# A change to a kernel

A Trainium2 kernel in raw Bass. Each change is traced through the code before it is run; then its result is given, and at the end why.

## The inputs

From the reference program:

~~~python
kernel_name = 'mk_macaron_d2_jaxref_r8_f7df9a'
~~~

The reference program's inputs, by name, type and shape:

~~~text
L0_attn_x: float32 [2, 1024, 256]
L0_attn_ln1_g: float32 [256]
L0_attn_ln1_b: float32 [256]
L0_attn_ln2_g: float32 [256]
L0_attn_ln2_b: float32 [256]
L0_attn_tm_decay: float32 [256]
L0_attn_tm_first: float32 [256]
L0_attn_tm_mk: float32 [1, 1, 256]
L0_attn_tm_mv: float32 [1, 1, 256]
L0_attn_tm_mr: float32 [1, 1, 256]
L0_attn_Wk: float32 [256, 256]
L0_attn_Wv: float32 [256, 256]
L0_attn_Wr: float32 [256, 256]
L0_attn_Wo: float32 [256, 256]
L0_attn_cm_mk: float32 [1, 1, 256]
L0_attn_cm_mr: float32 [1, 1, 256]
L0_attn_Wkey: float32 [1024, 256]
L0_attn_Wval: float32 [256, 1024]
L0_attn_Wcr: float32 [256, 256]
L0_ffn_gate_w: float32 [256, 8]
L0_ffn_w_gate: float32 [8, 256, 176]
L0_ffn_w_up: float32 [8, 256, 176]
L0_ffn_w_down: float32 [8, 176, 256]
L0_ffn_sw_gate: float32 [256, 352]
L0_ffn_sw_up: float32 [256, 352]
L0_ffn_sw_down: float32 [352, 256]
L1_attn_W_in: float32 [768, 256]
L1_attn_b_in: float32 [768]
L1_attn_W_out: float32 [256, 256]
L1_attn_b_out: float32 [256]
L1_ffn_gate_w: float32 [256, 32]
L1_ffn_wg: float32 [32, 256, 96]
L1_ffn_wu: float32 [32, 256, 96]
L1_ffn_wd: float32 [32, 96, 256]
L1_ffn_sg: float32 [256, 192]
L1_ffn_su: float32 [256, 192]
L1_ffn_sd: float32 [192, 256]
~~~

## The kernel

This version passes the check below. Parts that the changes do not touch are left out, as marked.

~~~python
from contextlib import ExitStack
import concourse.bass as bass
from concourse import mybir
F32 = mybir.dt.float32
F32R = mybir.dt.float32r
ACT = mybir.ActivationFunctionType
ALU = mybir.AluOpType
AX = mybir.AxisListType
P = 128
D = 256
KD = D // P
BATCH, SEQ = 2, 1024
NTOK = BATCH * SEQ
BT = 512
NB = NTOK // BT
QB = SEQ // BT
NT = BT // P
EPS = 1e-5
CW = 3 * D
PW = 2 * D
SLOT = 2 * CW
class Ffn:
    def __init__(self, experts, top, width, shared, first_slot, nslots):
        self.E, self.K = experts, top
        self.per = P // experts
        self.routed = width // self.per
        self.shared = -(-shared // P)
        self.C = self.routed + self.shared
        self.slot = [(first_slot + c) % nslots for c in range(self.C)]
NSLOTS = 26
L0 = Ffn(8, 2, 176, 352, 0, NSLOTS)
L1 = Ffn(32, 6, 96, 192, L0.C, NSLOTS)
assert L1.C == NSLOTS
A0_PIECES = 13
A0_HID = 8
# ... lines 36 to 43 left out
VEC = ["ln1_g", "ln1_b", "ln2_g", "ln2_b", "tm_first", "tm_mk", "tm_mv", "tm_mr", "cm_mk", "cm_mr", "b_out"]
VCOL = {n: KD * i for i, n in enumerate(VEC)}
BIN = KD * len(VEC)
NV = BIN + 8
ROUTE0, ROUTE1 = 9, 9
LN_STEPS = 3
A0_STEPS, A1_STEPS = 21, 13
JOBS = 2 * NB
B_ITEMS = L0.C + A0_HID
def program(nc, x_in, w0, w1, wa0, wa1, gate0, gate1, vecs, cs, ident_in, out):
    place = [32 * -(-nc.sbuf_base // 32)]
    def sb(name, shape, dt, at=None):
        size = 4
        for n in shape[1:]:
            size *= n
        if at is None:
            at = place[0]
            place[0] += 32 * -(-size // 32)
        return nc.alloc_sbuf_tensor_at(name, shape, dt, offset=at)
    with ExitStack() as ctx:
        def sem(name):
            return ctx.enter_context(nc.semaphore(name))
        wbyte = place[0]
        W = sb("W", [P, NSLOTS * SLOT], F32R)
        X = sb("X", [P, NB, KD, BT], F32)
        XN = sb("XN", [P, 4, KD, BT], F32R)
        Cn = sb("Cn", [P, KD, BT], F32)
        tm_at = place[0]
        Tm = sb("Tm", [P, KD, BT], F32)
        sum_hi = sb("sum_hi", [P, BT], F32R)
        sum_lo = sb("sum_lo", [P, BT], F32R, tm_at + 4 * BT)
        S = sb("S", [P, 2, BT], F32)
        HL = sb("HL", [P, 2, 2, BT], F32R)
        rsd = sb("rsd", [P, 2, NT], F32)
        CB = sb("CB", [P, BT], F32)
        stage_at = place[0]
        stage = sb("stage", [P, 3 * CW], F32)
        ident = sb("ident", [P, P], F32)
        ones = sb("ones", [P, P], F32R)
# ... lines 83 to 89 left out
        apart = sb("apart", [P, QB, KD], F32)
        Acol = sb("Acol", [P, KD], F32)
# ... lines 92 to 94 left out
        XA = sb("XA", [P, KD, BT], F32, at0)
        Hb = sb("Hb", [P, KD, BT + 2], F32, at0 + 4096)
        OP = sb("OP", [P, 2, KD, BT], F32R, at0 + 4096 + 4 * KD * (BT + 2) + 16)
        M = sb("M", [P, KD, BT], F32, stage_at)
        Dl = sb("Dl", [P, KD, BT], F32, stage_at + 4096)
        QQ = sb("QQ", [P, QB, KD, BT], F32, at1)
        XR = sb("XR", [P, QB, KD, BT], F32, at1 + 8192)
        CS = sb("CS", [P, 2, BT], F32, at1 + 16384)
        KK = sb("KK", [P, KD, BT], F32, at1 + 20480)
        ps = ctx.enter_context(nc.psum_tensor("ps", [P, 8, BT], F32))
        YB, GB, AUX = 0, 2, 6
        def chunk_w(f, c, what, part, k):
            a = f.slot[c] * SLOT + part * CW + {"gate": 0, "up": D, "down": 2 * D}[what] + k * P
            return W[:, a:a + P]
        def piece_w(at, i, part, a):
            a = at + i * 2 * PW + part * PW + a
            return W[:, a:a + P]
        def col(name, k):
            return vec[:, VCOL[name] + k:VCOL[name] + k + 1]
        def bcol(m):
            return vec[:, BIN + m:BIN + m + 1]
        def xblock(b):
            return X[:, bass.ds(b, 1)].rearrange("p a k t -> p (a k) t")
        def xn(b, part):
            return XN[:, bass.ds((b % 2) * 2 + part, 1)].rearrange("p a k t -> p (a k) t")
        def both(row):
            return row.unsqueeze(1).broadcast_to([P, KD, BT])
# ... lines 122 to 128 left out
        x_ready = sem("x_ready")
# ... lines 130 to 146 left out
        lnj = Ln("lnj")
# ... lines 148 to 178 left out
        class Attn1Sems:
            def __init__(self, name):
                self.v = sem(name + "_v")
                self.kvq = sem(name + "_kvq")
                self.rot = sem(name + "_rot")
                self.k2 = sem(name + "_k2")
                self.ksq = sem(name + "_ksq")
                self.ksum = sem(name + "_ksum")
# ... lines 187 to 195 left out
        F0, F1, A0, A1 = FfnSems("f0"), FfnSems("f1"), Attn0Sems("a0"), Attn1Sems("a1")
        order1b = [0, 1] + list(range(A1_SLOT0 + A1_EVICTED, L1.C)) + list(range(A1_SLOT0, A1_SLOT0 + A1_EVICTED))
        order0, order1a = list(range(L0.C)), list(range(L1.C))
        LAST0 = (JOBS - 1) * L0.C + NB * A0_HID
# ... lines 200 to 261 left out
        def _(pe):
            mm = nc.tensor.matmul
            def product(dst, terms):
                passes = [(l[0], r[0]) for l, r in terms] + [(l[1], r[0]) for l, r in terms] + [(l[0], r[1]) for l, r in terms]
                for n, (l, r) in enumerate(passes):
                    last = mm(dst, l, r, start=(n == 0), stop=(n == len(passes) - 1))
                return last
            def ln_mean(L, r):
                pe.wait_ge(L.sum_ready, r + 1)
                mm(ps[:, AUX + 1, :], ones[:, :], sum_hi[:, :], start=True, stop=False)
                mm(ps[:, AUX + 1, :], ones[:, :], sum_lo[:, :], start=False, stop=True).then_inc(L.stat, 1)
            def ln_squares(L, r):
                pe.wait_ge(L.sq, r + 1)
                for t in range(NT):
                    for k in range(KD):
                        last = mm(ps[:, AUX, t:t + 1], Tm[:, k, t * P:(t + 1) * P], ones[:, 0:1].bitcast(F32), start=(k == 0), stop=(k == KD - 1))
                last.then_inc(L.stat, 1)
            def ln_spread(L, r):
                pe.wait_ge(L.diag, r + 1)
                mm(ps[:, AUX + 1, :], ones[:, :].bitcast(F32), Tm[:, 0, :], start=True, stop=True).then_inc(L.stat, 1)
# ... lines 282 to 315 left out
            def slot(f, fs, w_of, n, t, r, xr, after, attention=None, final=None):
                C = f.C
                def down(i):
                    c = w_of[1][i]
                    pe.wait_ge(fs.lo, t + i + 1)
                    for part_w, part_h in ((0, 0), (1, 0), (0, 1)):
                        for m in range(KD):
                            last = mm(ps[:, YB + m, :], chunk_w(f, c, "down", part_w, m), HL[:, part_h, i % 2, :],
                                      start=(i == 0 and part_w == part_h), stop=(i == C - 1 and part_h == 1))
                    last.then_inc(fs.down, 1)
                for i in range(1, C):
                    up(f, fs, w_of, n, i, r)
                    if i == 2:
                        pe.wait_ge(fs.rep, n + 1)
                        for tile in range(NT):
                            last = nc.tensor.transpose(ps[:, AUX, tile * P:(tile + 1) * P],
                                                       Cn[:, 0, tile * P:(tile + 1) * P], ident[:, :])
                        last.then_inc(fs.turned, 1)
                    if attention:
                        attention(i)
                    elif i == 5:
                        pe.wait_ge(fs.cb, n + 1)
                        ln_mean(lnj, r + 1)
                    elif i == 7:
                        ln_squares(lnj, r + 1)
                    elif i == 9:
                        ln_spread(lnj, r + 1)
                    if i == 3:
                        pe.wait_ge(x_ready, xr)
                        if final:
                            pe.wait_ge(out_copied, n - NB + 1)
                    if i >= 3:
                        down(i - 3)
                down(C - 3)
                down(C - 2)
                if attention:
                    attention("ahead of the last product")
                    down(C - 1)
                    attention("channel mixing")
                else:
                    if after:
                        after()
                    down(C - 1)
                if final:
                    pe.wait_ge(x_ready, xr + 1)
                    for tile in range(NT):
                        for k in range(KD):
                            a = (tile % 2) * D + k * P
                            last = nc.tensor.transpose(ps[:, YB + tile // 2, a:a + P], Tm[:, k, tile * P:(tile + 1) * P], ident[:, :])
                    last.then_inc(out_turned, 1)
            def attn0(ph, fs, n, t, r, xr, after):
# ... lines 367 to 383 left out
                def down(h):
                    pe.wait_ge(fs.lo, t + L0.C + h + 1)
                    for part_w, part_h in ((0, 0), (1, 0), (0, 1)):
                        for m in range(KD):
                            last = mm(ps[:, YB + m, :], piece_w(A0_AT, 5 + h, part_w, D + m * P), HL[:, part_h, h % 2, :],
                                      start=(h == 0 and part_w == part_h), stop=(h == A0_HID - 1 and part_h == 1))
                    last.then_inc(fs.down, 1)
                def do(i):
                    if i == 2:
                        ln_mean(lni, 2 * b)
                    if i == 3:
                        pe.wait_ge(fs.cb, n + 1)
                        ln_squares(lni, 2 * b)
                    if i == 5:
                        pe.wait_ge(lni.diag, 2 * b + 1)
                        mm(ps[:, AUX, :], ones[:, :].bitcast(F32), Tm[:, 0, :], start=True, stop=True)
                        mm(ps[:, AUX + 1, :], ones[:, :].bitcast(F32), Tm[:, 1, :], start=True, stop=True).then_inc(lni.stat, 1)
                    if i == 8:
                        pe.wait_ge(w_ready, piece_of[("a0", A0_PIECES - 1)] + 1)
                        project(0, 0, mixed0)
                    if i == 9:
                        pe.wait_ge(ph.ww, b + 1)
                        project(2, 1, mixed1)
                    if i == 10:
                        pe.wait_ge(ph.sig, b + 1)
                        project(1, 2, mixed0)
                    if i == 12:
                        project(3, 3, mixed1)
                    if i == 13:
                        ln_mean(lni, 2 * b + 1)
                    if i == "ahead of the last product":
                        ln_squares(lni, 2 * b + 1)
                    if i == "channel mixing":
                        ln_spread(lni, 2 * b + 1)
                        pe.wait_ge(ph.mix_lo, b * 6 + 5)
                        for h in range(A0_HID):
                            hidden(h)
                            if h == 2:
                                project(4, 5, mixed1)
                                pe.wait_ge(x_ready, xr + 1)
                            if h == 3:
                                pe.wait_ge(ph.sr, b + 1)
                                ln_mean(lnj, r + 1)
                            if h == 5:
                                ln_squares(lnj, r + 1)
                            if h == 6:
                                ln_spread(lnj, r + 1)
                            if h >= 2:
                                down(h - 2)
                        down(A0_HID - 2)
                        after()
                        down(A0_HID - 1)
                return do
            def attn1(ph):
                with pe.Fori(0, BATCH) as s:
                    for q in range(QB):
                        b = s * QB + q
                        r = JOBS + NB + b
                        if q == 0:
                            pe.wait_ge(w_ready, piece_of[("a1", A1_PIECES - 1)] + 1)
                        pe.wait_ge(lnj.xn, r + 1)
                        op = [(XN[:, 2 * (q % 2), k, :], XN[:, 2 * (q % 2) + 1, k, :]) for k in range(KD)]
                        for m, bank in enumerate((2, 3, 4, 5, 0, 1, 2, 3)):
                            if m == 0 and q == 0:
                                pe.wait_ge(x_ready, 5 * NB + b)
                            if m == 0 and q == 1:
                                pe.wait_ge(ph.q, b)
                                pe.wait_ge(ph.q2, b)
                            if m == 6:
                                pe.wait_ge(ph.rot, b + 1)
                            product(ps[:, bank, :],
                                    [((piece_w(A1_AT, m // 2, 0, k * D + (m % 2) * P), piece_w(A1_AT, m // 2, 1, k * D + (m % 2) * P)), op[k])
                                     for k in range(KD)]).then_inc(ph.kvq, 1)
                        pe.wait_ge(ph.ksum, b + 1)
                        mm(ps[:, AUX, :], ones[:, :], sum_hi[:, :], start=True, stop=False)
                        mm(ps[:, AUX, :], ones[:, :], sum_lo[:, :], start=False, stop=True).then_inc(ph.kstat, 1)
                        ln_mean(lnj, r + 1)
                        ln_squares(lnj, r + 1)
                        ln_spread(lnj, r + 1)
                    for q in range(QB):
                        b = s * QB + q
                        pe.wait_ge(ph.mix_lo, b + 1)
                        if q == 1:
                            pe.wait_ge(x_ready, 5 * NB + b)
                        for m in range(KD):
                            last = product(ps[:, YB + m, :],
                                           [((piece_w(A1_AT, 4, 0, k * D + m * P), piece_w(A1_AT, 4, 1, k * D + m * P)),
                                             (HL[:, 0, k, :], HL[:, 1, k, :])) for k in range(KD)])
                        last.then_inc(ph.y, 1)
# ... lines 473 to 494 left out
        def _(act):
            fn = nc.scalar.activation
            def ln_sq(L, r):
                act.wait_ge(L.centred, r + 1)
                fn(Tm[:, :, :], Cn[:, :, :], ACT.Square).then_inc(L.sq, 1)
            def ln_std(L, r):
                act.wait_ge(L.stat, 3 * r + 2)
                fn(rsd[:, 0, :], ps[:, AUX, 0:NT], ACT.Sqrt, bias=epsv[:, :]).then_inc(L.std, 1)
            def ln_xh(r, par):
                act.wait_ge(lnj.xnf, r + 1)
                fn(idle[:, 1:2], epsv[:, :], ACT.Copy)
                fn(xn(par, 0), Cn[:, :, :], ACT.Copy).then_inc(lnj.xh, 1)
            act.sem_inc(out_copied, 1)
            act.wait_ge(consts_ready, 1)
# ... lines 509 to 511 left out
            def copy_out(b):
                act.wait_ge(out_turned, b + 1)
                act.wait_ge(out_free, b + 1)
                fn(stage[:, 0:NT * D], ps[:, YB:YB + 2, :], ACT.Copy).then_inc(out_copied, 1)
            def slot(f, fs, n, t, r, attention=None, final=False):
                C = f.C
                scores = Cn[:, 1, 0:NT * (f.E + 8)].rearrange("p (t e) -> p t e", t=NT)
                if f is L0:
                    act.wait_ge(fs.zed, n + 1)
                    fn(scores[:, :, 0:f.E], scores[:, :, 0:f.E], ACT.Exp).then_inc(fs.score, 1)
                else:
                    act.wait_ge(fs.logits, n + 1)
                    fn(scores[:, :, 0:f.E], ps[:, AUX + 1, 0:NT * f.E].rearrange("p (t e) -> p t e", t=NT),
                       ACT.Sigmoid).then_inc(fs.score, 1)
                def turned():
                    act.wait_ge(fs.turned, n + 1)
                    fn(CB[:, :], ps[:, AUX, :], ACT.Copy).then_inc(fs.cb, 1)
                def lead_hidden(i):
                    if i < f.shared:
                        act.wait_ge(fs.prod, n * C + i + 1)
                    else:
                        act.wait_ge(fs.gated, n * f.routed + i - f.shared + 1)
                    hidden_hi(fs, t + i, i % 2)
                for i in range(C):
                    silu(fs, t + i, i % 2)
                    if i == 2:
                        turned()
                    if i > 0:
                        lead_hidden(i - 1)
                    if attention:
                        attention(i)
                    elif i == 5:
                        ln_sq(lnj, r + 1)
                    elif i == 7:
                        ln_std(lnj, r + 1)
                    elif i == 10:
                        ln_xh(r + 1, r + 1)
                lead_hidden(C - 1)
                if attention:
                    attention(C)
                if final:
                    copy_out(n - NB)
            def silu(fs, t, half):
                act.wait_ge(fs.gu, t + 1)
                if not isinstance(t, int) or t > 1:
                    act.wait_ge(fs.lo, t - 1)
                fn(S[:, half, :], ps[:, GB + 2 * half, :], ACT.Silu).then_inc(fs.silu, 1)
            def hidden_hi(fs, t, half):
                if not isinstance(t, int) or t > 1:
                    act.wait_ge(fs.down, t - 1)
                fn(HL[:, 0, half, :], S[:, half, :], ACT.Copy).then_inc(fs.hi, 1)
            def attn0(ph, fs, n, t, r):
                b = n - 1
                def lead(i, buf):
                    act.wait_ge(ph.mixed, b * 6 + i + 1)
                    if buf:
                        fn(idle[:, 1:2], epsv[:, :], ACT.Copy)
                    fn(OP[:, 0] if buf == 0 else xn(r + 1, 0), M[:, :, :], ACT.Copy).then_inc(ph.mix_hi, 1)
                def do(i):
                    if i == 2:
                        ln_sq(lni, 2 * b)
                    if i == 3:
                        ln_std(lni, 2 * b)
                        act.wait_ge(ph.v2, b + 1)
                        fn(small[:, 1, :], small[:, 0, :], ACT.Sqrt, bias=epsv[:, :]).then_inc(ph.std2, 1)
                    if i == 6:
                        lead(0, 0)
                    if i == 7:
                        lead(1, 1)
                    if i == 8:
                        act.wait_ge(ph.proj, b * 5 + 1)
                        for k in range(KD):
                            last = fn(Cn[:, k, :], ps[:, AUX + k, :], ACT.Identity, bias=col("tm_first", k))
                        last.then_inc(ph.ww, 1)
                        lead(2, 0)
                    if i == 9:
                        act.wait_ge(ph.proj, b * 5 + 2)
                        fn(Dl[:, :, :], ps[:, AUX:AUX + 2, :], ACT.Sigmoid).then_inc(ph.sig, 1)
                        act.wait_ge(ph.arg, b + 1)
                        fn(Tm[:, :, :], Cn[:, :, :], ACT.Exp)
                        fn(Cn[:, :, :], Cn[:, :, :], ACT.Exp, scale=-1.0).then_inc(ph.e2, 1)
                    if i == 10:
                        lead(3, 1)
                    if i == 13:
                        ln_sq(lni, 2 * b + 1)
                    if i == L0.C:
                        ln_std(lni, 2 * b + 1)
                        lead(4, 0)
                        lead(5, 1)
                        for h in range(A0_HID):
                            silu(fs, t + L0.C + h, h % 2)
                            if h > 0:
                                act.wait_ge(fs.silu, t + L0.C + h)
                                hidden_hi(fs, t + L0.C + h - 1, (h - 1) % 2)
                            if h == 2:
                                act.wait_ge(ph.proj, b * 5 + 5)
                                fn(Dl[:, :, :], ps[:, AUX:AUX + 2, :], ACT.Sigmoid).then_inc(ph.sr, 1)
                            if h == 3:
                                ln_sq(lnj, r + 1)
                            if h == 5:
                                ln_std(lnj, r + 1)
                            if h == 6:
                                ln_xh(r + 1, r + 1)
                        act.wait_ge(fs.silu, t + B_ITEMS)
                        hidden_hi(fs, t + L0.C + A0_HID - 1, 1)
                return do
            def attn1(ph):
                with act.Fori(0, BATCH) as s:
                    for q in range(QB):
                        b = s * QB + q
                        r = JOBS + NB + b
                        act.wait_ge(ph.kvq, 8 * b + 3)
                        act.wait_ge(ph.v, b * A1_STEPS + 1)
                        fn(KK[:, 1, :], ps[:, 4, :], ACT.Identity, bias=bcol(2)).then_inc(ph.k2, 1)
                        act.wait_ge(ph.rot, b + 1)
                        act.wait_ge(ph.k2, b + 1)
                        fn(Tm[:, 0, :], KK[:, 0, :], ACT.Square)
                        fn(Tm[:, 1, :], KK[:, 1, :], ACT.Square).then_inc(ph.ksq, 1)
                        act.wait_ge(ph.kstat, b + 1)
                        fn(Tm[:, 0, :], ps[:, AUX, :], ACT.Sqrt, scale=float(D)).then_inc(ph.knorm, 1)
                        act.wait_ge(ph.kvq, 8 * b + 8)
                        fn(QQ[:, q, 1, :], ps[:, 3, :], ACT.Identity, bias=bcol(7)).then_inc(ph.q2, 1)
                        ln_sq(lnj, r + 1)
                        ln_std(lnj, r + 1)
                        ln_xh(r + 1, q + 1)
                    for q in range(QB):
                        b = s * QB + q
                        act.wait_ge(ph.mixed, b + 1)
                        fn(HL[:, 0, :, :], KK[:, :, :], ACT.Copy).then_inc(ph.mix_hi, 1)
            slot(L0, F0, 0, 0, 0)
            with act.Fori(1, NB + 1) as n:
                t = L0.C + (n - 1) * B_ITEMS
                slot(L0, F0, n, t, n, attn0(A0, F0, n, t, n))
            with act.Fori(NB + 1, JOBS) as n:
                slot(L0, F0, n, n * L0.C + NB * A0_HID, n)
            act.wait_ge(F0.lo, LAST0 + L0.C)
            slot(L1, F1, 0, 0, JOBS)
            with act.Fori(1, NB) as n:
                slot(L1, F1, n, n * L1.C, JOBS + n)
            attn1(A1)
            with act.Fori(NB, JOBS) as n:
                slot(L1, F1, n, n * L1.C, JOBS + NB + n, final=True)
        @block.vector
        def _(dve):
            tt, ts, stt, copy = nc.vector.tensor_tensor, nc.vector.tensor_scalar, nc.vector.scalar_tensor_tensor, nc.vector.tensor_copy
            class Steps:
                def __init__(self, s, base):
                    self.s, self.base, self.n = s, base, 0
                def do(self, ins):
                    self.n += 1
                    ins.then_inc(self.s, 1)
                def sync(self):
                    dve.wait_ge(self.s, self.base + self.n)
            def ln_sum(L, r, src):
                st = Steps(L.v, LN_STEPS * r)
                st.do(tt(Tm[:, 0, :], src[:, 0], src[:, 1], ALU.add))
                st.sync()
                st.do(copy(sum_hi[:, :], Tm[:, 0, :]))
                st.sync()
                tt(sum_lo[:, :], Tm[:, 0, :], sum_hi[:, :].bitcast(F32), ALU.subtract).then_inc(L.sum_ready, 1)
            def ln_centre(L, r, src):
                dve.wait_ge(L.stat, 3 * r + 1)
                tt(Cn[:, :, :], src, both(ps[:, AUX + 1, :]), ALU.subtract).then_inc(L.centred, 1)
            def ln_diag(L, r):
                st = Steps(L.v, LN_STEPS * r)
                st.n = 2
                dve.wait_ge(L.std, r + 1)
                st.do(nc.vector.reciprocal(rsd[:, 1, :], rsd[:, 0, :]))
                st.sync()
                stt(Tm[:, 0, :].rearrange("p (t j) -> p t j", t=NT), ident[:, :].unsqueeze(1).broadcast_to([P, NT, P]), float(D),
                    rsd[:, 1, :].unsqueeze(2).broadcast_to([P, NT, P]), ALU.mult, ALU.mult).then_inc(L.diag, 1)
            def ln_norm(L, r, dst):
                dve.wait_ge(L.stat, 3 * r + 3)
                tt(dst, Cn[:, :, :], both(ps[:, AUX + 1, :]), ALU.mult).then_inc(L.xnf, 1)
            def ln_xl(r, par):
                dve.wait_ge(lnj.xh, r + 1)
                tt(xn(par, 1), Cn[:, :, :], xn(par, 0).bitcast(F32), ALU.subtract).then_inc(lnj.xn, 1)
# ... lines 689 to 702 left out
            def route(ph, f, b):
# ... lines 704 to 747 left out
                if f is L1:
                    st.do(tt(rest[:, :, 0:E], rest[:, :, 0:E], over(c), ALU.mult))
                    st.sync()
                copy(rep, rest[:, :, 0:E].unsqueeze(3).broadcast_to([P, NT, E, f.per])).then_inc(ph.rep, 1)
                assert st.n == (ROUTE0 if f is L0 else ROUTE1), st.n
            def slot(f, fs, n, t, r, xr, attention=None, final=False):
                C = f.C
                here, nxt = xblock(n % NB), xblock((n + 1) % NB)
                route(fs, f, n)
                for i in range(C):
                    dve.wait_ge(fs.silu, t + i + 1)
                    rows = S[:, i % 2, :]
                    tt(rows, rows, ps[:, GB + 2 * (i % 2) + 1, :], ALU.mult).then_inc(fs.prod, 1)
                    if i >= f.shared:
                        if i == f.shared:
                            dve.wait_ge(fs.cb, n + 1)
                        dve.wait_ge(fs.prod, n * C + i + 1)
                        tt(rows, rows, CB[:, :], ALU.mult).then_inc(fs.gated, 1)
                    if i > 0:
                        remainder(fs, t + i - 1, (i - 1) % 2)
                    if attention:
                        attention(i)
                    elif i == 3:
                        dve.wait_ge(x_ready, xr)
                        ln_sum(lnj, r + 1, nxt)
                    elif i == 5:
                        ln_centre(lnj, r + 1, nxt)
                    elif i == 7:
                        ln_diag(lnj, r + 1)
                    elif i == 9:
                        ln_norm(lnj, r + 1, Cn[:, :, :])
                    elif i == 10:
                        ln_xl(r + 1, r + 1)
                remainder(fs, t + C - 1, (C - 1) % 2)
                dve.wait_ge(fs.down, t + C)
                stt(Tm[:, :, :] if final else here, ps[:, YB:YB + 2, :], 0.5, here, ALU.mult, ALU.add).then_inc(x_ready, 1)
                if attention:
                    attention(C)
            def remainder(fs, t, half):
                dve.wait_ge(fs.hi, t + 1)
                tt(HL[:, 1, half, :], S[:, half, :], HL[:, 0, half, :].bitcast(F32), ALU.subtract).then_inc(fs.lo, 1)
            def attn0(ph, fs, n, t, r, xr):
                b = n - 1
                st = Steps(ph.v, b * A0_STEPS)
                src, nxt = xblock(b), xblock((n + 1) % NB)
                prev, cur = Hb[:, :, 0:BT], Hb[:, :, 1:BT + 1]
                def column(at, which):
                    return halo[:, bass.ds(at, 1), which, :].rearrange("p a k -> p k a")
# ... lines 796 to 804 left out
                def mix(name):
                    for k in range(KD):
                        last = stt(M[:, k, :], Dl[:, k, :], col(name, k), Hb[:, k, 0:BT], ALU.mult, ALU.add)
                    last.then_inc(ph.mixed, 1)
                def split(i, hi, lo):
                    dve.wait_ge(ph.mix_hi, b * 6 + i + 1)
                    tt(lo, M[:, :, :], hi.bitcast(F32), ALU.subtract).then_inc(ph.mix_lo, 1)
                    dve.wait_ge(ph.mix_lo, b * 6 + i + 1)
                mixed0, mixed1 = (OP[:, 0], OP[:, 1]), (xn(r + 1, 0), xn(r + 1, 1))
                def diagonal(dst, column):
                    return stt(dst.rearrange("p (t j) -> p t j", t=NT), ident[:, :].unsqueeze(1).broadcast_to([P, NT, P]), float(D),
                               column.unsqueeze(2).broadcast_to([P, NT, P]), ALU.mult, ALU.mult)
                def do(i):
                    if i == 0:
                        ln_sum(lni, 2 * b, src)
                    if i == 2:
                        ln_centre(lni, 2 * b, src)
                    if i == 3:
# ... lines 823 to 879 left out
                    if i == L0.C:
# ... lines 881 to 898 left out
                            if h == 7:
                                ln_xl(r + 1, r + 1)
                        remainder(fs, t + L0.C + A0_HID - 1, 1)
                        dve.wait_ge(fs.down, t + B_ITEMS)
                        dve.wait_ge(ph.sr, b + 1)
                        st.do(tt(Dl[:, :, :], Dl[:, :, :], ps[:, YB:YB + 2, :], ALU.mult))
                        st.sync()
                        st.do(tt(Dl[:, :, :], Dl[:, :, :], XA[:, :, :], ALU.add))
                        st.sync()
                        tt(src, src, Dl[:, :, :], ALU.add).then_inc(x_ready, 1)
                        assert st.n == A0_STEPS, st.n
                return do
            def attn1(ph):
                with dve.Fori(0, BATCH) as s:
                    for q in range(QB):
                        b = s * QB + q
                        r = JOBS + NB + b
                        st = Steps(ph.v, b * A1_STEPS)
                        dve.wait_ge(lnj.xn, r + 1)
                        st.do(copy(XR[:, q], Cn[:, :, :]))
                        dve.wait_ge(cs_landed, 16 * (b + 1))
                        def rotate(dst, m, bank_a, bank_b):
                            st.do(stt(Tm[:, 0, :], ps[:, bank_a, :], bcol(m), CS[:, 0, :], ALU.add, ALU.mult))
                            st.do(stt(Tm[:, 1, :], ps[:, bank_b, :], bcol(m + 1), CS[:, 1, :], ALU.add, ALU.mult))
                            st.sync()
                            return tt(dst, Tm[:, 0, :], Tm[:, 1, :], ALU.add)
                        dve.wait_ge(ph.kvq, 8 * b + 2)
                        rotate(KK[:, 0, :], 0, 2, 3).then_inc(ph.rot, 1)
                        dve.wait_ge(ph.ksq, b + 1)
                        st.do(tt(Tm[:, 0, :], Tm[:, 0, :], Tm[:, 1, :], ALU.add))
                        st.sync()
                        st.do(copy(sum_hi[:, :], Tm[:, 0, :]))
                        st.sync()
                        tt(sum_lo[:, :], Tm[:, 0, :], sum_hi[:, :].bitcast(F32), ALU.subtract).then_inc(ph.ksum, 1)
                        dve.wait_ge(ph.kvq, 8 * b + 5)
                        for k in range(KD):
                            st.do(stt(KK[:, k, :], ps[:, (5, 0)[k], :], bcol(3 + k), KK[:, k, :], ALU.add, ALU.mult))
                        dve.wait_ge(ph.knorm, b + 1)
                        st.do(ts(Tm[:, 0, :], Tm[:, 0, :], 1e-12, None, ALU.max))
                        st.sync()
                        st.do(nc.vector.reciprocal(Tm[:, 0, :], Tm[:, 0, :]))
                        st.sync()
                        for k in range(KD):
                            st.do(stt(KK[:, k, :], KK[:, k, :], 1.0, Tm[:, 0, :], ALU.mult, ALU.mult,
                                      accum_out=apart[:, q, k:k + 1]))
                        st.sync()
                        dve.wait_ge(ph.kvq, 8 * b + 7)
                        st.do(stt(Tm[:, 0, :], ps[:, 1, :], bcol(5), CS[:, 0, :], ALU.add, ALU.mult))
                        st.do(stt(Tm[:, 1, :], ps[:, 2, :], bcol(6), CS[:, 1, :], ALU.add, ALU.mult))
                        st.sync()
                        tt(QQ[:, q, 0, :], Tm[:, 0, :], Tm[:, 1, :], ALU.add).then_inc(ph.q, 1)
                        nxt = xblock((b + 1) % NB)
                        dve.wait_ge(x_ready, 5 * NB + s * QB)
                        dve.wait_ge(ph.q, b + 1)
                        ln_sum(lnj, r + 1, nxt)
                        ln_centre(lnj, r + 1, nxt)
                        ln_diag(lnj, r + 1)
                        ln_norm(lnj, r + 1, Cn[:, :, :])
                        ln_xl(r + 1, q + 1)
                        assert st.n == A1_STEPS, st.n
                    for q in range(QB):
                        b = s * QB + q
                        st = Steps(ph.kv, b * 3)
                        st.do(tt(Acol[:, :], apart[:, 0, :], apart[:, 1, :], ALU.add))
                        st.sync()
                        dve.wait_ge(ph.q2, s * QB + QB)
                        for k in range(KD):
                            last = ts(KK[:, k, :], QQ[:, q, k, :], Acol[:, k:k + 1], None, ALU.mult)
                        last.then_inc(ph.mixed, 1)
                        dve.wait_ge(ph.mix_hi, b + 1)
                        tt(HL[:, 1, :, :], KK[:, :, :], HL[:, 0, :, :].bitcast(F32), ALU.subtract).then_inc(ph.mix_lo, 1)
                        dve.wait_ge(ph.mix_lo, b + 1)
                        dve.wait_ge(ph.y, b + 1)
                        for k in range(KD):
                            st.do(stt(KK[:, k, :], ps[:, YB + k, :], col("b_out", k), XR[:, q, k, :], ALU.add, ALU.add))
                        st.sync()
                        tt(xblock(b), xblock(b), KK[:, :, :], ALU.add).then_inc(x_ready, 1)
                        dve.wait_ge(x_ready, 5 * NB + b + 1)
            slot(L0, F0, 0, 0, 0, NB)
            with dve.Fori(1, NB + 1) as n:
                t, xr = L0.C + (n - 1) * B_ITEMS, NB + 2 * n - 1
                slot(L0, F0, n, t, n, xr, attn0(A0, F0, n, t, n, xr))
            with dve.Fori(NB + 1, JOBS) as n:
                slot(L0, F0, n, n * L0.C + NB * A0_HID, n, 2 * NB + n)
            with dve.Fori(0, NB) as n:
                slot(L1, F1, n, n * L1.C, JOBS + n, 4 * NB + n)
            attn1(A1)
            with dve.Fori(NB, JOBS) as n:
                slot(L1, F1, n, n * L1.C, JOBS + NB + n, 5 * NB + n, final=True)
def chunks(gate, up, down, per):
    import numpy as np
    E, _, H = gate.shape
    C = H // per
    def io(w):
        w = w.reshape(E, KD, P, C, per).transpose(3, 2, 1, 0, 4)
        return w.reshape(C, P, KD * P)
    d = down.reshape(E, C, per, D).transpose(1, 0, 2, 3).reshape(C, P, D)
    return np.concatenate([io(gate), io(up), d], axis=2)
# ... lines 997 to 1006 left out
def by_k(w):
    return w.reshape(KD, P, -1).transpose(1, 0, 2).reshape(P, -1)
def kernel(**inputs):
# ... lines 1010 to 1043 left out
    aps = {n: nc.dram_tensor(n, v.shape, F32, kind="ExternalInput").ap() for n, v in arrays.items()}
    out = nc.dram_tensor("out", (NTOK, D), F32, kind="ExternalOutput").ap()
# ... lines 1046 to 1049 left out
~~~

## The check

Each version is built for the chip and then run in the instruction-level simulator with its race detector on. The run must end, and the outputs must be finite and agree with the reference within bounds. A version can fail by a data race, a semaphore race, a deadlock, NaN or inf, wrong values, a read of memory that it has not written, or a refusal by the build. The simulator fills memory that was never written with NaN and refuses most reads of bytes that still belong to an earlier tile. The race detector takes semaphore waits and drains, with what follows from them, as order. Queue order serves between TensorE's matmuls and transposes, except in the row-tile case below; on another engine it does not order a compute instruction's write after an earlier compute instruction's read, whatever the distance. It also counts as data races, when nothing orders them, two engines on one PSUM bank and 32-partition quadrant, reads included; two matmuls from different row tiles of one tiling mode into one bank and quadrant; and two Pool instructions in which different Q7 cores both read or both write the same 16 partitions, the cores being counted from each operand's start partition. A wait on an engine's compute instruction covers its earlier compute instructions. Most reads of SBUF or PSUM bytes last written under another tensor's name are refused, padding included.

## Change 1, to the kernel above

~~~diff
--- before.py
+++ after.py
@@ -47,7 +47,7 @@
 NV = BIN + 8
 ROUTE0, ROUTE1 = 9, 9
 LN_STEPS = 3
-A0_STEPS, A1_STEPS = 21, 13
+A0_STEPS, A1_STEPS = 21, 12
 JOBS = 2 * NB
 B_ITEMS = L0.C + A0_HID
 def program(nc, x_in, w0, w1, wa0, wa1, gate0, gate1, vecs, cs, ident_in, out):
@@ -72,9 +72,12 @@
         Tm = sb("Tm", [P, KD, BT], F32)
         sum_hi = sb("sum_hi", [P, BT], F32R)
         sum_lo = sb("sum_lo", [P, BT], F32R, tm_at + 4 * BT)
+        s_at = place[0]
         S = sb("S", [P, 2, BT], F32)
+        hl_at = place[0]
         HL = sb("HL", [P, 2, 2, BT], F32R)
         rsd = sb("rsd", [P, 2, NT], F32)
+        cb_at = place[0]
         CB = sb("CB", [P, BT], F32)
         stage_at = place[0]
         stage = sb("stage", [P, 3 * CW], F32)
@@ -101,6 +104,11 @@
         XR = sb("XR", [P, QB, KD, BT], F32, at1 + 8192)
         CS = sb("CS", [P, 2, BT], F32, at1 + 16384)
         KK = sb("KK", [P, KD, BT], F32, at1 + 20480)
+        key_sq = sb("key_sq", [P, KD, BT], F32, hl_at)
+        turn = sb("turn", [P, KD, BT], F32, hl_at + 8 * BT)
+        ksum_hi = sb("ksum_hi", [P, BT], F32R, cb_at)
+        ksum_lo = sb("ksum_lo", [P, BT], F32R, s_at)
+        key_norm = sb("key_norm", [P, BT], F32, s_at + 4 * BT)
         ps = ctx.enter_context(nc.psum_tensor("ps", [P, 8, BT], F32))
         YB, GB, AUX = 0, 2, 6
         def chunk_w(f, c, what, part, k):
@@ -180,6 +188,7 @@
             def __init__(self, name):
                 self.v = sem(name + "_v")
                 self.kvq = sem(name + "_kvq")
+                self.xr = sem(name + "_xr")
                 self.rot = sem(name + "_rot")
                 self.k2 = sem(name + "_k2")
                 self.ksq = sem(name + "_ksq")
@@ -428,8 +437,9 @@
                                 ln_squares(lnj, r + 1)
                             if h == 6:
                                 ln_spread(lnj, r + 1)
-                            if h >= 2:
-                                down(h - 2)
+                            if h >= 3:
+                                down(h - 3)
+                        down(A0_HID - 3)
                         down(A0_HID - 2)
                         after()
                         down(A0_HID - 1)
@@ -454,10 +464,12 @@
                             product(ps[:, bank, :],
                                     [((piece_w(A1_AT, m // 2, 0, k * D + (m % 2) * P), piece_w(A1_AT, m // 2, 1, k * D + (m % 2) * P)), op[k])
                                      for k in range(KD)]).then_inc(ph.kvq, 1)
+                            if m == 5:
+                                ln_mean(lnj, r + 1)
                         pe.wait_ge(ph.ksum, b + 1)
-                        mm(ps[:, AUX, :], ones[:, :], sum_hi[:, :], start=True, stop=False)
-                        mm(ps[:, AUX, :], ones[:, :], sum_lo[:, :], start=False, stop=True).then_inc(ph.kstat, 1)
-                        ln_mean(lnj, r + 1)
+                        mm(ps[:, AUX, :], ones[:, :], ksum_hi[:, :], start=True, stop=False)
+                        mm(ps[:, AUX, :], ones[:, :], ksum_lo[:, :], start=False, stop=True).then_inc(ph.kstat, 1)
+                        pe.wait_ge(ph.knorm, b + 1)
                         ln_squares(lnj, r + 1)
                         ln_spread(lnj, r + 1)
                     for q in range(QB):
@@ -620,24 +632,31 @@
                     for q in range(QB):
                         b = s * QB + q
                         r = JOBS + NB + b
+                        if q == 0:
+                            act.wait_ge(x_ready, 5 * NB + b)
+                            act.wait_ge(lnj.xn, r + 1)
+                        fn(XR[:, q], Cn[:, :, :], ACT.Copy).then_inc(ph.xr, 1)
                         act.wait_ge(ph.kvq, 8 * b + 3)
-                        act.wait_ge(ph.v, b * A1_STEPS + 1)
+                        if q == 1:
+                            act.wait_ge(ph.v, b * A1_STEPS)
                         fn(KK[:, 1, :], ps[:, 4, :], ACT.Identity, bias=bcol(2)).then_inc(ph.k2, 1)
                         act.wait_ge(ph.rot, b + 1)
                         act.wait_ge(ph.k2, b + 1)
-                        fn(Tm[:, 0, :], KK[:, 0, :], ACT.Square)
-                        fn(Tm[:, 1, :], KK[:, 1, :], ACT.Square).then_inc(ph.ksq, 1)
+                        fn(key_sq[:, 0, :], KK[:, 0, :], ACT.Square)
+                        fn(key_sq[:, 1, :], KK[:, 1, :], ACT.Square).then_inc(ph.ksq, 1)
+                        ln_sq(lnj, r + 1)
                         act.wait_ge(ph.kstat, b + 1)
-                        fn(Tm[:, 0, :], ps[:, AUX, :], ACT.Sqrt, scale=float(D)).then_inc(ph.knorm, 1)
+                        fn(key_norm[:, :], ps[:, AUX, :], ACT.Sqrt, scale=float(D)).then_inc(ph.knorm, 1)
                         act.wait_ge(ph.kvq, 8 * b + 8)
                         fn(QQ[:, q, 1, :], ps[:, 3, :], ACT.Identity, bias=bcol(7)).then_inc(ph.q2, 1)
-                        ln_sq(lnj, r + 1)
                         ln_std(lnj, r + 1)
                         ln_xh(r + 1, q + 1)
                     for q in range(QB):
                         b = s * QB + q
                         act.wait_ge(ph.mixed, b + 1)
-                        fn(HL[:, 0, :, :], KK[:, :, :], ACT.Copy).then_inc(ph.mix_hi, 1)
+                        if q == 1:
+                            act.wait_ge(ph.y, b)
+                        fn(HL[:, 0, :, :], (KK, Tm)[q][:, :, :], ACT.Copy).then_inc(ph.mix_hi, 1)
             slot(L0, F0, 0, 0, 0)
             with act.Fori(1, NB + 1) as n:
                 t = L0.C + (n - 1) * B_ITEMS
@@ -750,10 +769,9 @@
                     st.sync()
                 copy(rep, rest[:, :, 0:E].unsqueeze(3).broadcast_to([P, NT, E, f.per])).then_inc(ph.rep, 1)
                 assert st.n == (ROUTE0 if f is L0 else ROUTE1), st.n
-            def slot(f, fs, n, t, r, xr, attention=None, final=False):
+            def slot(f, fs, n, t, r, xr, after, attention=None, final=False):
                 C = f.C
                 here, nxt = xblock(n % NB), xblock((n + 1) % NB)
-                route(fs, f, n)
                 for i in range(C):
                     dve.wait_ge(fs.silu, t + i + 1)
                     rows = S[:, i % 2, :]
@@ -779,6 +797,8 @@
                     elif i == 10:
                         ln_xl(r + 1, r + 1)
                 remainder(fs, t + C - 1, (C - 1) % 2)
+                if after and not attention:
+                    after()
                 dve.wait_ge(fs.down, t + C)
                 stt(Tm[:, :, :] if final else here, ps[:, YB:YB + 2, :], 0.5, here, ALU.mult, ALU.add).then_inc(x_ready, 1)
                 if attention:
@@ -786,7 +806,7 @@
             def remainder(fs, t, half):
                 dve.wait_ge(fs.hi, t + 1)
                 tt(HL[:, 1, half, :], S[:, half, :], HL[:, 0, half, :].bitcast(F32), ALU.subtract).then_inc(fs.lo, 1)
-            def attn0(ph, fs, n, t, r, xr):
+            def attn0(ph, fs, n, t, r, xr, after):
                 b = n - 1
                 st = Steps(ph.v, b * A0_STEPS)
                 src, nxt = xblock(b), xblock((n + 1) % NB)
@@ -899,6 +919,7 @@
                             if h == 7:
                                 ln_xl(r + 1, r + 1)
                         remainder(fs, t + L0.C + A0_HID - 1, 1)
+                        after()
                         dve.wait_ge(fs.down, t + B_ITEMS)
                         dve.wait_ge(ph.sr, b + 1)
                         st.do(tt(Dl[:, :, :], Dl[:, :, :], ps[:, YB:YB + 2, :], ALU.mult))
@@ -914,59 +935,55 @@
                         b = s * QB + q
                         r = JOBS + NB + b
                         st = Steps(ph.v, b * A1_STEPS)
-                        dve.wait_ge(lnj.xn, r + 1)
-                        st.do(copy(XR[:, q], Cn[:, :, :]))
+                        nxt = xblock((b + 1) % NB)
+                        def rotate(dst, m, bank_a, bank_b):
+                            st.do(stt(turn[:, 0, :], ps[:, bank_a, :], bcol(m), CS[:, 0, :], ALU.add, ALU.mult))
+                            st.do(stt(turn[:, 1, :], ps[:, bank_b, :], bcol(m + 1), CS[:, 1, :], ALU.add, ALU.mult))
+                            st.sync()
+                            return tt(dst, turn[:, 0, :], turn[:, 1, :], ALU.add)
                         dve.wait_ge(cs_landed, 16 * (b + 1))
-                        def rotate(dst, m, bank_a, bank_b):
-                            st.do(stt(Tm[:, 0, :], ps[:, bank_a, :], bcol(m), CS[:, 0, :], ALU.add, ALU.mult))
-                            st.do(stt(Tm[:, 1, :], ps[:, bank_b, :], bcol(m + 1), CS[:, 1, :], ALU.add, ALU.mult))
-                            st.sync()
-                            return tt(dst, Tm[:, 0, :], Tm[:, 1, :], ALU.add)
                         dve.wait_ge(ph.kvq, 8 * b + 2)
                         rotate(KK[:, 0, :], 0, 2, 3).then_inc(ph.rot, 1)
+                        dve.wait_ge(x_ready, 5 * NB + s * QB)
+                        ln_sum(lnj, r + 1, nxt)
                         dve.wait_ge(ph.ksq, b + 1)
-                        st.do(tt(Tm[:, 0, :], Tm[:, 0, :], Tm[:, 1, :], ALU.add))
-                        st.sync()
-                        st.do(copy(sum_hi[:, :], Tm[:, 0, :]))
-                        st.sync()
-                        tt(sum_lo[:, :], Tm[:, 0, :], sum_hi[:, :].bitcast(F32), ALU.subtract).then_inc(ph.ksum, 1)
-                        dve.wait_ge(ph.kvq, 8 * b + 5)
+                        st.do(tt(key_norm[:, :], key_sq[:, 0, :], key_sq[:, 1, :], ALU.add))
+                        st.sync()
+                        st.do(copy(ksum_hi[:, :], key_norm[:, :]))
+                        st.sync()
+                        tt(ksum_lo[:, :], key_norm[:, :], ksum_hi[:, :].bitcast(F32), ALU.subtract).then_inc(ph.ksum, 1)
+                        dve.wait_ge(ph.xr, b + 1)
+                        ln_centre(lnj, r + 1, nxt)
+                        dve.wait_ge(ph.kvq, 8 * b + 7)
+                        rotate(QQ[:, q, 0, :], 5, 1, 2).then_inc(ph.q, 1)
                         for k in range(KD):
                             st.do(stt(KK[:, k, :], ps[:, (5, 0)[k], :], bcol(3 + k), KK[:, k, :], ALU.add, ALU.mult))
+                        ln_diag(lnj, r + 1)
                         dve.wait_ge(ph.knorm, b + 1)
-                        st.do(ts(Tm[:, 0, :], Tm[:, 0, :], 1e-12, None, ALU.max))
-                        st.sync()
-                        st.do(nc.vector.reciprocal(Tm[:, 0, :], Tm[:, 0, :]))
+                        st.do(ts(key_norm[:, :], key_norm[:, :], 1e-12, None, ALU.max))
+                        st.sync()
+                        st.do(nc.vector.reciprocal(key_norm[:, :], key_norm[:, :]))
+                        ln_norm(lnj, r + 1, Cn[:, :, :])
                         st.sync()
                         for k in range(KD):
-                            st.do(stt(KK[:, k, :], KK[:, k, :], 1.0, Tm[:, 0, :], ALU.mult, ALU.mult,
+                            st.do(stt(KK[:, k, :], KK[:, k, :], 1.0, key_norm[:, :], ALU.mult, ALU.mult,
                                       accum_out=apart[:, q, k:k + 1]))
-                        st.sync()
-                        dve.wait_ge(ph.kvq, 8 * b + 7)
-                        st.do(stt(Tm[:, 0, :], ps[:, 1, :], bcol(5), CS[:, 0, :], ALU.add, ALU.mult))
-                        st.do(stt(Tm[:, 1, :], ps[:, 2, :], bcol(6), CS[:, 1, :], ALU.add, ALU.mult))
-                        st.sync()
-                        tt(QQ[:, q, 0, :], Tm[:, 0, :], Tm[:, 1, :], ALU.add).then_inc(ph.q, 1)
-                        nxt = xblock((b + 1) % NB)
-                        dve.wait_ge(x_ready, 5 * NB + s * QB)
+                        ln_xl(r + 1, q + 1)
+                        st.sync()
                         dve.wait_ge(ph.q, b + 1)
-                        ln_sum(lnj, r + 1, nxt)
-                        ln_centre(lnj, r + 1, nxt)
-                        ln_diag(lnj, r + 1)
-                        ln_norm(lnj, r + 1, Cn[:, :, :])
-                        ln_xl(r + 1, q + 1)
                         assert st.n == A1_STEPS, st.n
+                    st = Steps(ph.kv, s * (1 + 2 * QB))
+                    st.do(tt(Acol[:, :], apart[:, 0, :], apart[:, 1, :], ALU.add))
+                    st.sync()
+                    dve.wait_ge(ph.q2, s * QB + QB)
+                    for q in range(QB):
+                        for k in range(KD):
+                            last = ts((KK, Tm)[q][:, k, :], QQ[:, q, k, :], Acol[:, k:k + 1], None, ALU.mult)
+                        last.then_inc(ph.mixed, 1)
                     for q in range(QB):
                         b = s * QB + q
-                        st = Steps(ph.kv, b * 3)
-                        st.do(tt(Acol[:, :], apart[:, 0, :], apart[:, 1, :], ALU.add))
-                        st.sync()
-                        dve.wait_ge(ph.q2, s * QB + QB)
-                        for k in range(KD):
-                            last = ts(KK[:, k, :], QQ[:, q, k, :], Acol[:, k:k + 1], None, ALU.mult)
-                        last.then_inc(ph.mixed, 1)
                         dve.wait_ge(ph.mix_hi, b + 1)
-                        tt(HL[:, 1, :, :], KK[:, :, :], HL[:, 0, :, :].bitcast(F32), ALU.subtract).then_inc(ph.mix_lo, 1)
+                        tt(HL[:, 1, :, :], (KK, Tm)[q][:, :, :], HL[:, 0, :, :].bitcast(F32), ALU.subtract).then_inc(ph.mix_lo, 1)
                         dve.wait_ge(ph.mix_lo, b + 1)
                         dve.wait_ge(ph.y, b + 1)
                         for k in range(KD):
@@ -974,17 +991,27 @@
                         st.sync()
                         tt(xblock(b), xblock(b), KK[:, :, :], ALU.add).then_inc(x_ready, 1)
                         dve.wait_ge(x_ready, 5 * NB + b + 1)
-            slot(L0, F0, 0, 0, 0, NB)
+            route0 = lambda n: lambda: route(F0, L0, n)
+            route1 = lambda n: lambda: route(F1, L1, n)
+            route0(0)()
+            slot(L0, F0, 0, 0, 0, NB, route0(1))
             with dve.Fori(1, NB + 1) as n:
                 t, xr = L0.C + (n - 1) * B_ITEMS, NB + 2 * n - 1
-                slot(L0, F0, n, t, n, xr, attn0(A0, F0, n, t, n, xr))
-            with dve.Fori(NB + 1, JOBS) as n:
-                slot(L0, F0, n, n * L0.C + NB * A0_HID, n, 2 * NB + n)
-            with dve.Fori(0, NB) as n:
-                slot(L1, F1, n, n * L1.C, JOBS + n, 4 * NB + n)
+                slot(L0, F0, n, t, n, xr, None, attn0(A0, F0, n, t, n, xr, route0(n + 1)))
+            with dve.Fori(NB + 1, JOBS - 1) as n:
+                slot(L0, F0, n, n * L0.C + NB * A0_HID, n, 2 * NB + n, route0(n + 1))
+            n = JOBS - 1
+            slot(L0, F0, n, LAST0, n, 2 * NB + n, route1(0))
+            with dve.Fori(0, NB - 1) as n:
+                slot(L1, F1, n, n * L1.C, JOBS + n, 4 * NB + n, route1(n + 1))
+            n = NB - 1
+            slot(L1, F1, n, n * L1.C, JOBS + n, 4 * NB + n, None)
             attn1(A1)
-            with dve.Fori(NB, JOBS) as n:
-                slot(L1, F1, n, n * L1.C, JOBS + NB + n, 5 * NB + n, final=True)
+            route1(NB)()
+            with dve.Fori(NB, JOBS - 1) as n:
+                slot(L1, F1, n, n * L1.C, JOBS + NB + n, 5 * NB + n, route1(n + 1), final=True)
+            n = JOBS - 1
+            slot(L1, F1, n, n * L1.C, JOBS + NB + n, 5 * NB + n, None, final=True)
 def chunks(gate, up, down, per):
     import numpy as np
     E, _, H = gate.shape
~~~

### Trace

1. The hunks, in diff order.
   - `A1_STEPS` goes from 13 to 12.
   - `s_at`, `hl_at`, `cb_at` are recorded. `key_sq` and `turn` alias HL, `ksum_hi` aliases CB, and `ksum_lo` and `key_norm` alias S.
   - A new semaphore `xr` is added to Attn1Sems.
   - PE attn0: the lag of `down` grows from 2 to 3.
   - PE attn1: `ln_mean` moves to m == 5, the key sum reads `ksum_*`, and a `knorm` wait is added.
   - ACT attn1: ACT now writes XR, squares into `key_sq`, runs `ln_sq` earlier and writes `key_norm`. The second loop uses KK or Tm by q.
   - DVE slot: `route` leaves the head of the slot. `after()` runs behind the last `remainder`, ahead of the `fs.down` wait.
   - DVE attn0: `after()` likewise.
   - DVE attn1 is reordered, and the Acol scaling is hoisted out of the q loop.
   - The DVE driver calls `route0`/`route1` one job ahead.

2. Step count. The first rotate gives 2, the `key_norm` sum 1, the `ksum_hi` copy 1, the second rotate 2, the KK loop 2, max 1, reciprocal 1, and the accum loop 2. That is 12, so the assert holds. For `ph.kv`, each s gives 1 + 2·QB = 5, and the base is s·5. The counts agree.

3. Alias sizes. HL is 2·2·512·4 = 8192 bytes. `key_sq` takes 0–4095 (HL[:,0]) and `turn` takes 4096–8191 (HL[:,1]). S is 4096 bytes, with `ksum_lo` and `key_norm` 2048 each. CB is 2048. No space is added.

4. Does `turn` overwrite HL while TensorE still reads it? DVE ends the last L1 slot with `dve.wait_ge(fs.down, t + C)`, so every down product has finished. ACT writes `key_sq` only after `ph.rot`, which follows that wait. For s = 1, DVE has waited on `ph.y`. Under the aliased names, each of the five is written before it is read, and HL is rewritten in full (`mix_hi`, `mix_lo`) before PE reads it. The second rotate rewrites `turn` after the `ksq` wait, which ACT reached through `ph.rot`. The next q follows `dve.wait_ge(ph.q, b + 1)`. All ordered.

5. `key_norm`, `ksum_*`. ACT's Sqrt overwrites `key_norm` after `kstat`, which follows `ksum`, so DVE's reads are over. DVE's max waits for `knorm`. The final `st.sync()` covers the accum reads before the next q writes. `ksum_hi` and `ksum_lo` are rewritten only after `knorm`, hence after PE's reads. ACT's later write of CB follows `fs.turned`, long after.

6. XR on ACT. At q = 0 ACT waits for `x_ready` ≥ 5·NB+b and `lnj.xn`. At q = 1 no new wait stands there; is Cn ready? ACT's own `ln_xh(r + 1, ...)` in q = 0 waited for `lnj.xnf` ≥ r+2, the write of that Cn. DVE's `ln_centre` overwrites Cn only after `ph.xr` ≥ b+1. KK[:,1] at q = 1 waits for `ph.v` ≥ 12·b, that is, all of the previous q's steps. At s = 1, q = 0 the `x_ready` wait covers KK and XR. No hole here.

7. PSUM banks in attn1. Products go to banks 2,3,4,5,0,1,2,3. The second rotate uses banks 1 and 2 (m = 5, 6) after `kvq` ≥ 8b+7. DVE now reads banks 5 and 0 after the `ph.q` increment, so PE's `ph.q` wait no longer covers them. PE's earlier `pe.wait_ge(lnj.xn, r + 1)` at q = 1 does, since `ln_xl` is later on DVE. ACT's read of AUX is covered by PE's `knorm` wait before `ln_squares`. The `ln_mean` at m == 5 needs `sum_ready`, which DVE gives after `kvq` ≥ 8b+2 and `x_ready`; there is no cycle.

8. Tm in the second loop. DVE writes Tm for q = 1 after `ln_norm` waited on the spread product, PE's last reader. ACT waits for `ph.y` ≥ b before it refills HL at q = 1. Satisfied.

9. PE attn0 lag 3: at h = 3..7 `down(0..4)` run, then 5, 6, `after()`, 7. Each h runs once, in order. HL half h%2 is refilled by ACT only after `fs.down` reaches the earlier one. ACT's hidden work for h needs the up product of h, issued before `down(h-3)`. The unseen `hidden` waits are not judged.

10. Route order. The calls cover jobs 0..7 once each in L0, then L1 0..3, attn1, 4..7. The last slot before attn1 passes None, so Cn is preserved for XR. `LAST0` = 7·C + 4·8 matches the t of job 7.

11. Can `route(n+1)` finish from its new place? `route` consumes the scores that ACT makes (`.then_inc(fs.score, 1)`); its wait is on an omitted line, but the routing needs those values. ACT makes them at the head of its slot n+1, so ACT must leave slot n first. In non-final slots ACT's last act is `lead_hidden(C - 1)`, which needs only `gated`, already given by DVE. PE runs its own `after()` before `down(C - 1)`, so the logits do not need DVE's later update of x. Those slots go through, and attn0 likewise ends in `hidden_hi`.

12. Final slots, first trip n = NB = 4. DVE: after `remainder(C-1)` it enters `route1(5)`, which needs job 5's scores (`fs.score` = 6). Behind it in program order stands `stt(Tm[:, :, :] if final else here, ...).then_inc(x_ready, 1)`, not yet issued. ACT: after `lead_hidden(C - 1)` comes `if final: copy_out(n - NB)`, that is `act.wait_ge(out_turned, 1)`; job 5's Sigmoid is in the next trip of ACT's Fori. PE: after `down(C - 1)`, `if final: pe.wait_ge(x_ready, xr + 1)`, then the Tm transposes and `last.then_inc(out_turned, 1)`.

13. Could `x_ready` already suffice? It stands at NB + 2·NB + NB + NB + NB = 6·NB = 24 after attn1. DVE's xr for n = 4 is 5·4+4 = 24, so the transposes need 25, which this very `stt` gives. PE's xr argument is on an unseen line; Tm's final contents come from no other instruction, so the wait has to be that one. The chain is then DVE waits on ACT's score 6, ACT on `out_turned` 1, PE on `x_ready` 25, and PE's 25 on DVE. In the version before, `route(5)` stood at the head of slot 5, behind the `stt`, which kept the chain open. The ACT slot is not in the diff, so its score did not move ahead of `copy_out`.

14. Weighing. The attn1 re-aliasing holds wherever the printed lines show it. The early `route` in final slots closes a three-engine cycle on every schedule, at the first final L1 job. The one inference is the wait for the score inside `route`. The forecast is a hang after attn1, with DVE, ACT and PE all waiting.

Verdict before the run: it deadlocks (chance of passing: 5 in 100).

### Result

The version failed with a data race.

~~~text
RaceCondition: Single-core race (core 0)
READ(X_50) without proper synchronization with prior op WRITE(X_50) which is DVE instruction #101, but this READ is only synchronized with DVE instructions through #99.
Prior Instruction I-6827 : DVE TensorScalarPtr wait:S[f0_down]>=14 out=[dt.float32@X_50_set:[[4096, 128], [1, 1024]]] in=[dt.float32@ps_set:[[4096, 128], [1, 1024]], 0.5, dt.float32@X_50_set:[[4096, 128], [1, 1024]]] op0=AluOpType.mult reverse0=False op1=AluOpType.add reverse1=False apply_transpose=False is_tensor_scalar_addr=False is_scalar_tensor_tensor=True is_tensor_tensor_scan=False negate_second_output=False  update:S[x_ready]++1
Current Instruction I-6841 : DVE TensorTensor out=[dt.float32@Tm_53_set:[[1024, 128], [1, 512]]] in=[dt.float32@X_50_set:R[DVE_tmp_6846][[4096, 128], [1, 512]], dt.float32@X_50_set:R[DVE_tmp_6852][[4096, 128], [1, 512]]] op=AluOpType.add  update:S[lni_dve]++1
~~~

## Trying a fix

The message sets a DVE read of X in `ln_sum(lni, 2 * b, src)` (output Tm, update `lni_dve`) against DVE write #101, slot 0's `stt` behind `f0_down` >= 14. The read is synchronized only through #99. Slot 1 reads b = 0, the block just written. Previously `route` stood between them, and its step waits likely covered the `stt`. Moving `after()` ahead of the `stt` removed that order; `fs.silu` at i == 0 does not supply it. The read needs `x_ready` >= `xr` = NB + 2n - 1, five at n = 1: four loads and this `stt`. Waiting at the read keeps routing early. Other `nxt` reads have their waits. Separately, steps 12 and 13's final-slot cycle remains; there `after()` must follow the `stt`.

~~~diff
--- before.py
+++ after.py
@@ -798,8 +798,10 @@
                         ln_xl(r + 1, r + 1)
                 remainder(fs, t + C - 1, (C - 1) % 2)
-                if after and not attention:
+                if after and not attention and not final:
                     after()
                 dve.wait_ge(fs.down, t + C)
                 stt(Tm[:, :, :] if final else here, ps[:, YB:YB + 2, :], 0.5, here, ALU.mult, ALU.add).then_inc(x_ready, 1)
+                if after and final:
+                    after()
                 if attention:
                     attention(C)
@@ -837,4 +839,5 @@
                 def do(i):
                     if i == 0:
+                        dve.wait_ge(x_ready, xr)
                         ln_sum(lni, 2 * b, src)
                     if i == 2:
~~~

`xr` counts every earlier update of X, all issued ahead of the new wait, so the wait can be met and orders the read. In final slots the `stt` now precedes routing, so PE can transpose, ACT can copy out and the next scores can follow. No counts or space change. The remaining risk lies in left-out routing lines and in the longer `down` lag against unseen DVE steps, which the first race could have hidden. Chance of passing: 77 in 100.

The patched version passed the check.

The run confirms that the race is gone and the patched version passes; it was not run on a chip. The `x_ready` wait cures the message's fault and undoes nothing. The hunk for final slots was not tested alone, and the cycle it targets was never run. It gives up early routing in final slots 4 to 6. "Other `nxt` reads have their waits" rests, for `attn0`, on left-out lines.

## Why change 1 failed

The check's rule decides: order on DVE comes from a wait or a drain that covers the earlier instruction, or from what follows from one, not from queue position. Before the change `route`, likely through its step waits, stood between the two; for L0 those lines are left out.

On a chip the harm is unclear. The Trainium skill's Vector engine page says the pipeline flush does not make a same-engine read-after-write safe, but measured one intervening DVE op as removing the stale read; here one intervenes.

The trace in hindsight. Steps 10 and 11 followed `route` to its new place but never asked what its waits had ordered at the old one. Step 10's "cover jobs 0..7 once each" checks calls; no step visited `do(0)`. The printed code showed the gap: `attn0` reads `src = xblock(b)` at i == 0 with no `x_ready` wait, while non-attention slots have one at i == 3.

Steps 12 and 13 trace a second fault that is likely real, with links through `route`'s unseen wait for the score and PE's unseen `xr`; the failing version stopped before reaching it. The count of 24 recounts correctly. The patched version routes after the `stt` in final slots, so its pass does not show whether that cycle hangs.

Step 14 was false in forecasting that hang as the outcome: it lies in the final L1 jobs, while the race is met at job 1. Its "The one inference" also left out PE's unseen `xr`, which step 13 had inferred. Step 11's "needs only `gated`" left out `hidden_hi`'s wait on `fs.down`, which does no harm there.

To carry over. When a block with semaphore waits moves away from between two instructions of one engine other than TensorE that touch the same bytes, at least one of them writing, check that a wait or a drain, or what follows from one, still orders the pair, starting with the first trip.
